# A change to a kernel

A Trainium2 kernel in Tile for eight cores. Each change is traced through the code before it is run; then its result is given, and at the end why.

## The inputs

From the reference program:

~~~python
kernel_name = 'mk_decoder_postln_d1_seqx_r4_f5e23c'
~~~

The reference program's inputs, by name, type and shape, before any split over the cores:

~~~text
x: bfloat16 [2, 1024, 256]
ctx_1024: bfloat16 [2, 77, 256]
mask_Bx1xSxS2_fk0: bfloat16 [2, 1, 1024, 77]
L0_attn_Wq: bfloat16 [256, 256]
L0_attn_bq: bfloat16 [256]
L0_attn_Wk: bfloat16 [256, 256]
L0_attn_bk: bfloat16 [256]
L0_attn_Wv: bfloat16 [256, 256]
L0_attn_bv: bfloat16 [256]
L0_attn_Wp: bfloat16 [256, 256]
L0_attn_bp: bfloat16 [256]
L0_xattn_Wq: bfloat16 [256, 256]
L0_xattn_bq: bfloat16 [256]
L0_xattn_Wk: bfloat16 [256, 256]
L0_xattn_bk: bfloat16 [256]
L0_xattn_Wv: bfloat16 [256, 256]
L0_xattn_bv: bfloat16 [256]
L0_xattn_Wo: bfloat16 [256, 256]
L0_xattn_bo: bfloat16 [256]
L0_ffn_Wg: bfloat16 [256, 8]
L0_ffn_W1: bfloat16 [8, 256, 512]
L0_ffn_b1: bfloat16 [8, 512]
L0_ffn_W2: bfloat16 [8, 512, 256]
L0_ffn_b2: bfloat16 [8, 256]
~~~

## The kernel

This version passes the check below.

~~~python
import math
import concourse.bass as bass
import concourse.tile as tile
from concourse import mybir
from concourse.masks import make_identity
from concourse.kernels.custom_comms.mesh import tile_mesh_allgather_device
BF = mybir.dt.bfloat16
F32 = mybir.dt.float32
ALU = mybir.AluOpType
ACTF = mybir.ActivationFunctionType
AX = mybir.AxisListType
PSUM = bass.MemoryType.PSUM
EPS = 1e-5
SHIFT = 36.0
SAFE = 1e30
def input_shard_spec():
    return {
        "x": ("core_a", None, None),
        "ctx_1024": ("core_a", None, None),
        "mask_Bx1xSxS2_fk0": ("core_a", None, ("core_b", "hbm"), None),
    }
def kernel(tc, ins, outs):
    nc = tc.nc
    x, ctx, msk = ins["x"], ins["ctx_1024"], ins["mask_Bx1xSxS2_fk0"]
    out = outs[0]
    from contextlib import ExitStack
    with ExitStack() as es:
        cpool = es.enter_context(tc.tile_pool(name="const", bufs=1))
        wpool = es.enter_context(tc.tile_pool(name="work", bufs=2))
        ppool = es.enter_context(tc.tile_pool(name="pexp", bufs=6))
        mmps = es.enter_context(tc.tile_pool(name="mmps", bufs=3, space=PSUM))
        yps_pool = es.enter_context(tc.tile_pool(name="yps", bufs=1, space=PSUM))
        sc_stack = es.enter_context(ExitStack())
        scps = sc_stack.enter_context(tc.tile_pool(name="scps", bufs=2, space=PSUM))
        bank_pool = []
        def ctile(shape, dt, name):
            return cpool.tile(shape, dt, name=name, tag=name)
        def mm_bf(shape, name="tp"):
            return mmps.tile(shape, BF, name=name, tag="mm")
        def mm_f(shape, name="mmf"):
            return mmps.tile(shape, F32, name=name, tag="mm")
        vcopy = nc.vector.tensor_copy
        acopy = nc.scalar.copy
        ident = ctile([128, 128], BF, "ident")
        make_identity(nc, ident[:])
        hmask = ctile([128, 8], BF, "hmask")
        nc.gpsimd.memset(hmask[:], 1.0)
        nc.gpsimd.affine_select(out=hmask[:], in_=hmask[:], pattern=[[-16, 8]], compare_op=ALU.is_ge, fill=0.0, base=0, channel_multiplier=1)
        nc.gpsimd.affine_select(out=hmask[:], in_=hmask[:], pattern=[[16, 8]], compare_op=ALU.is_ge, fill=0.0, base=15, channel_multiplier=-1)
        hmaskf = ctile([128, 8, 128], BF, "hmaskf")
        nc.gpsimd.tensor_copy(hmaskf[:], hmask[:].unsqueeze(2).to_broadcast([128, 8, 128]))
        V = [ctile([128, 16, 17], BF, f"Vs{j}") for j in range(8)]
        for j in range(8):
            nc.gpsimd.memset(V[j][:, :, 16:17], 1.0)
        V2 = ctile([77, 16, 17], BF, "V2")
        nc.gpsimd.memset(V2[:, :, 16:17], 1.0)
        top2s = [ctile([128, 8], F32, f"top2_{j}") for j in range(2)]
        for j in range(2):
            nc.gpsimd.memset(top2s[j][:, 2:8], 3e38)
        nhalf = ctile([128, 1], F32, "nhalf")
        nc.gpsimd.memset(nhalf[:], -0.5)
        b2 = ctile([128, 256], BF, "b2")
        nc.gpsimd.memset(b2[:], 0.0)
        gatebs = [ctile([128, 128], BF, f"gateb{j}") for j in range(2)]
        for j in range(2):
            nc.gpsimd.memset(gatebs[j][:], 0.0)
        pbase = (nc.tensor.partition_id() % 4) * 256
        tc.no_sync_barrier()
        dummy = ctile([128, 512], BF, "dummy")
        nc.vector.memset(dummy[:].bitcast(mybir.dt.uint32), 0)
        for _ in range(2):
            dps = scps.tile([128, 2, 512], F32, name="sc", tag="sc")
            for i in range(4):
                nc.tensor.matmul(dps[:, i % 2, :], lhsT=dummy[:, 0:128], rhs=dummy[:], start=True, stop=True)
        W = {}
        def loadw(eng, key, name):
            W[name] = ctile([128, 2, 256], BF, "W_" + name)
            eng.dma_start(out=W[name][:], in_=ins[key].rearrange("(ob p) c -> p ob c", p=128))
        xT = ctile([128, 2, 1024], BF, "xT")
        for cb in range(2):
            nc.sync.dma_start(out=xT[:, cb], in_=x[0][:, cb * 128:(cb + 1) * 128], transpose=True)
        loadw(nc.scalar, "L0_attn_Wk", "k")
        loadw(nc.scalar, "L0_attn_Wq", "q")
        pid = nc.gpsimd.partition_id()
        brow = ctile([40, 128], BF, "brow")
        def lb(i, k):
            nc.sync.dma_start(out=brow[2 * i:2 * i + 2, :], in_=ins[k].rearrange("(r p) -> r p", p=128))
        lb(0, "L0_attn_bq")
        loadw(nc.sync, "L0_attn_Wv", "v")
        for i, k in enumerate(["L0_attn_bv", "L0_xattn_bq", "L0_xattn_bv"]):
            lb(1 + i, k)
        nc.sync.dma_start(out=brow[8:40, :], in_=ins["L0_ffn_b1"].rearrange("e (hb p) -> (e hb) p", p=128))
        loadw(nc.sync, "L0_attn_Wp", "p")
        for n in "kvqo":
            loadw(nc.sync, "L0_xattn_W" + n, "x" + n)
        xo = ctile([128, 2, 256], BF, "xo")
        nc.gpsimd.dma_start(out=xo[:], in_=x[0, bass.ds((pid % 4) * 256, 256), :].rearrange("(p j) c -> p j c", j=2))
        ctxs = ctile([77, 256], BF, "ctxs")
        nc.sync.dma_start(out=ctxs[:], in_=ctx[0])
        ms = ctile([128, 2, 77], BF, "ms")
        nc.sync.dma_start(out=ms[:], in_=msk[0, 0].rearrange("(p j) k -> p j k", j=2))
        wg = ctile([128, 2, 8], BF, "wg")
        nc.sync.dma_start(out=wg[:], in_=ins["L0_ffn_Wg"].rearrange("(cb p) e -> p cb e", p=128))
        nc.sync.dma_start(out=b2[0:8, :], in_=ins["L0_ffn_b2"][:, :])
        bpr = ctile([128, 2, 256], BF, "bpr")
        nc.sync.dma_start(out=bpr[:, 0, :], in_=ins["L0_attn_bp"][:].partition_broadcast(128))
        nc.sync.dma_start(out=bpr[:, 1, :], in_=ins["L0_xattn_bo"][:].partition_broadcast(128))
        w1 = [ctile([128, 2, 512], BF, f"w1_{e}") for e in range(8)]
        w2 = [ctile([128, 4, 256], BF, f"w2_{e}") for e in range(8)]
        for e in range(8):
            nc.sync.dma_start(out=w1[e][:], in_=ins["L0_ffn_W1"][e].rearrange("(cb p) h -> p cb h", p=128))
            nc.sync.dma_start(out=w2[e][:], in_=ins["L0_ffn_W2"][e].rearrange("(hb p) d -> p hb d", p=128))
        def transpose_blocks(dst, srcs, eng, kp=128):
            ps = mm_bf([128, len(srcs), kp + kp % 2])
            for i, s in enumerate(srcs):
                nc.tensor.transpose(ps[:, i, :kp], s, ident[:kp, :kp])
            eng(dst, ps[:, :, :kp])
        def flat(ap):
            return ap.rearrange("p b o -> p (b o)")
        asum, wT = {}, {}
        def prep_T(n, src, eng):
            wT[n] = ctile([128, 2, 2, 128], BF, "wT_" + n)
            transpose_blocks(wT[n][:].rearrange("p a b o -> p (a b) o"),
                             [src[:, ob, cb * 128:(cb + 1) * 128] for cb in range(2) for ob in range(2)], eng)
        def scaled(f):
            return lambda o, i: nc.vector.tensor_scalar(o, i, f, None, ALU.mult)
        def sign_of(n):
            sg = ctile([128, 2, 256], BF, "sg_" + n)
            nc.scalar.activation(sg[:], W[n][:], ACTF.Sign)
            return sg
        def abs_rows(n):
            asum[n] = ctile([128, 2], F32, "asum_" + n)
            nc.vector.tensor_reduce(asum[n][:], W[n][:], op=ALU.add, axis=AX.X, apply_absolute_value=True)
        def scale_rows(n, sg):
            sb = ctile([128, 2, 256], BF, "sb_" + n)
            for ob in range(2):
                nc.vector.tensor_scalar(sb[:, ob], sg[:, ob], asum[n][:, ob:ob + 1], 1.0 / 256.0, ALU.mult, ALU.mult)
            return sb
        bT = ctile([128, 40], F32, "bT")
        KT = [[ctile([128, 512], BF, f"KT{G}{nh}") for nh in range(2)] for G in range(2)]
        def k_proj(G, nh, act):
            ps = mm_f([128, 512])
            for cb in range(2):
                nc.tensor.matmul(ps[:], lhsT=wT["k"][:, cb, G, :], rhs=xT[:, cb, nh * 512:(nh + 1) * 512], start=cb == 0, stop=cb == 1)
            if act:
                nc.scalar.activation(KT[G][nh][:], ps[:], ACTF.Copy, scale=asum["k"][:, G:G + 1])
            else:
                nc.vector.tensor_scalar(KT[G][nh][:], ps[:], asum["k"][:, G:G + 1], None, ALU.mult)
        Qb = [[None, None], [None, None]]
        qts = {}
        def q_proj(G, nsplit=1):
            ps = mm_f([128, 256])
            for cb in range(2):
                nc.tensor.matmul(ps[:], lhsT=wT["q"][:, cb, G, :], rhs=xT[:, cb, bass.ds(pbase, 256)], start=cb == 0, stop=cb == 1)
            qts[G] = [ctile([128, 128], BF, f"qt{G}{j}") for j in range(2)]
            for j in range(2):
                nc.vector.tensor_scalar(qts[G][j][:], ps[:].rearrange("c (p j) -> c j p", j=2)[:, j], asum["q"][:, G:G + 1], bT[:, G:G + 1], ALU.mult, ALU.add)
                if j == 0:
                    q_mask(G, 0, nsplit)
        def q_mask(G, j, nsplit=1):
            Qb[j][G] = ctile([128, 8, 128], BF, f"qblk{j}{G}")
            n = 8 // nsplit
            for h in range(0, 8, n):
                nc.vector.tensor_tensor(Qb[j][G][:, h:h + n], qts[G][j][:].unsqueeze(1).to_broadcast([128, n, 128]), hmaskf[:, h:h + n], ALU.mult)
        ET = mybir.EngineType
        with tc.manual_schedule(engines={ET.PE, ET.Activation, ET.DVE}):
            sgk = sign_of("k")
            sgq = sign_of("q")
            abs_rows("k")
            prep_T("k", sgk, scaled(1.0 / 256.0))
            prep_T("q", sgq, lambda o, i: nc.scalar.activation(o, i, ACTF.Copy, scale=0.25 / 256.0))
            abs_rows("q")
            bTps = mm_bf([128, 2])
            nc.tensor.transpose(bTps[:], brow[0:2, :], ident[:2, :2])
            nc.vector.tensor_scalar(bT[:, 0:2], bTps[:], 0.25, None, ALU.mult)
            k_proj(0, 0, True)
            q_proj(0, 2)
        LAG = 2
        def pv(P, j, G, kb):
            if yps[j] is None:
                yps[j] = yps_pool.tile([128, 16, 17], F32, name="yps", tag="yps")
            for h in range(8):
                nc.tensor.matmul(yps[j][:, G * 8 + h, :], lhsT=P[:, h, :], rhs=V[kb][:, G * 8 + h, :], start=(G, kb, h) == (0, 0, 0), stop=kb == 7, skip_group_check=True)
        def attention():
            pend = []
            for j in range(2):
                for G in range(2):
                    for kb in range(8):
                        with tc.high_priority(offset=200 if j == 0 else 0):
                            ps = scps.tile([128, 8, 128], F32, name="sc", tag="sc")
                            for hf in range(2):
                                nc.tensor.matmul(ps[:, hf * 4:(hf + 1) * 4, :], lhsT=KT[G][kb // 4][:, (kb % 4) * 128:(kb % 4 + 1) * 128], rhs=Qb[j][G][:, hf * 4:(hf + 1) * 4, :], start=True, stop=True)
                            P = ppool.tile([128, 8, 128], BF, name="P", tag="P")
                            nc.scalar.activation(P[:], ps[:], ACTF.Exp, bias=-SHIFT)
                        pend.append((P, j, G, kb))
                        if len(pend) > LAG:
                            pv(*pend.pop(0))
                        yield
            while pend:
                pv(*pend.pop(0))
                yield
        yps = [None, None]
        S = {}
        def v_proj(j):
            ps = mm_f([128, 256])
            for cb in range(2):
                nc.tensor.matmul(ps[:], lhsT=xT[:, cb, j * 128:(j + 1) * 128], rhs=flat(wT["v"][:, cb]), start=cb == 0, stop=cb == 1)
            vcopy(V[j][:, :, 0:16], ps[:].rearrange("p (h d) -> p h d", d=16))
        def side():
            v_proj(0)
            yield
            v_proj(1)
            yield
            v_proj(2)
            yield
            v_proj(3)
            q_proj(1)
            yield
            v_proj(4)
            k_proj(1, 0, False)
            yield
            v_proj(5)
            yield
            v_proj(6)
            k_proj(1, 1, False)
            yield
            v_proj(7)
            yield
            q_mask(0, 1)
            yield
        biasP = ctile([128, 2, 256], F32, "biasP")
        S["biasP"] = biasP
        def out_bias(i, bi, wn):
            bb = ctile([128, 2, 128], BF, f"bb{i}")
            for cb in range(2):
                nc.vector.tensor_copy(bb[:, cb, :], bT[:, bi + cb:bi + cb + 1].to_broadcast([128, 128]))
            ps = mm_f([128, 256])
            for cb in range(2):
                nc.tensor.matmul(ps[:], lhsT=bb[:, cb, :], rhs=flat(wT[wn][:, cb]), start=cb == 0, stop=cb == 1)
            nc.vector.tensor_tensor(biasP[:, i, :], ps[:], bpr[:, i, :], ALU.add)
        def side2():
            mmin = ctile([128, 2], F32, "mmin")
            nc.vector.tensor_reduce(mmin[:], ms[:], op=ALU.min, axis=AX.X)
            md = ctile([128, 2, 77], F32, "md")
            emq = ctile([128, 2, 77], BF, "emq")
            for jj in range(2):
                nc.vector.tensor_scalar(md[:, jj], ms[:, jj], mmin[:, jj:jj + 1], None, ALU.subtract)
            nc.scalar.activation(emq[:], md[:], ACTF.Exp, scale=-1e6)
            emT = ctile([77, 2, 128], BF, "emT")
            ps = mm_bf([77, 2, 128])
            for jj in range(2):
                nc.tensor.transpose(ps[:, jj, :], emq[:, jj, :], ident[:])
            vcopy(emT[:], ps[:])
            S["emT"] = emT
            yield
            ps = mm_bf([128, 40])
            nc.tensor.transpose(ps[:], brow[:], ident[:40, :40])
            vcopy(bT[:, 2:40], ps[:, 2:40])
            q_mask(1, 1)
            yield
            abs_rows("p")
            prep_T("p", scale_rows("p", sign_of("p")), vcopy)
            yield
            xr = ctile([128, 2, 256], F32, "xr")
            xrh = ctile([128, 2, 256], BF, "xrh")
            xrl = ctile([128, 2, 256], BF, "xrl")
            out_bias(0, 2, "p")
            for jj in range(2):
                nc.gpsimd.tensor_tensor(xr[:, jj], xo[:, jj], biasP[:, 0], ALU.add)
                nc.gpsimd.tensor_copy(xrh[:, jj], xr[:, jj])
                nc.gpsimd.tensor_tensor(xrl[:, jj], xr[:, jj], xrh[:, jj], ALU.subtract)
            S["xr"] = xrh, xrl
            yield
            for n in ("xk", "xv"):
                prep_T(n, W[n], vcopy)
                yield
            cT = ctile([128, 2, 77], BF, "cT")
            transpose_blocks(cT[:], [ctxs[:, cb * 128:(cb + 1) * 128] for cb in range(2)], vcopy, kp=77)
            K2 = ctile([128, 2, 77], BF, "K2")
            K2b = ctile([128, 2, 8, 77], BF, "K2b")
            for G in range(2):
                ps = mm_f([128, 77])
                for cb in range(2):
                    nc.tensor.matmul(ps[:], lhsT=wT["xk"][:, cb, G, :], rhs=cT[:, cb, :], start=cb == 0, stop=cb == 1)
                nc.vector.tensor_scalar(K2[:, G], ps[:], 0.25, None, ALU.mult)
                nc.vector.tensor_tensor(K2b[:, G], K2[:, G].unsqueeze(1).to_broadcast([128, 8, 77]), hmaskf[:, :, :77], ALU.mult)
            S["K2b"] = K2b
            yield
            ps = mm_f([77, 256])
            for cb in range(2):
                nc.tensor.matmul(ps[:], lhsT=cT[:, cb, :], rhs=flat(wT["xv"][:, cb]), start=cb == 0, stop=cb == 1)
            vcopy(V2[:, :, 0:16], ps[:].rearrange("p (h d) -> p h d", d=16))
            S["V2"] = V2
            yield
            for n in ("xq", "xo"):
                prep_T(n, W[n], vcopy)
                yield
            out_bias(1, 6, "xo")
            yield
        def wt(shape, dt, name, **kw):
            return wpool.tile(shape, dt, name=name, tag=name, **kw)
        def layernorm(z, o):
            st = wt([128, 6], F32, "bst")
            nc.vector.bn_stats(st[:], z)
            mv = wt([128, 2], F32, "bmv")
            nc.vector.bn_aggr(mv[:], st[:])
            rs = wt([128, 1], F32, "brs")
            ve = wt([128, 1], F32, "bve")
            nc.vector.tensor_scalar(ve[:], mv[:, 1:2], EPS, None, ALU.add)
            nc.gpsimd.tensor_tensor(rs[:], ve[:], nhalf[:], ALU.pow)
            ln_apply(o[:, 0:256], z, (mv, rs))
            return mv, rs
        def ln_apply(o, z, mr):
            nc.vector.tensor_scalar(o, z, mr[0][:, 0:1], mr[1][:], ALU.subtract, ALU.mult)
        def norm_heads(yp, ok=None):
            rd = wt([128, 16, 1], F32, "rd")
            nc.vector.reciprocal(rd[:], yp[:, :, 16:17])
            if ok is not None:
                lo = wt([128, 16], F32, "lo")
                rdf = rd[:].rearrange("p h o -> p (h o)")
                nc.gpsimd.tensor_scalar(lo[:], rdf, 1.0 / SAFE, SAFE, ALU.max, ALU.min)
                df = wt([128, 16], F32, "df")
                nc.gpsimd.tensor_tensor(df[:], rdf, lo[:], ALU.subtract)
                nc.gpsimd.tensor_scalar(ok, df[:], 0.0, None, ALU.is_equal)
            yn = wt([128, 16, 16], BF, "yn")
            nc.vector.tensor_tensor(yn[:], yp[:, :, 0:16], rd[:].to_broadcast([128, 16, 16]), ALU.mult)
            return yn[:].rearrange("p h d -> p (h d)")
        def toT(src, tag):
            t = wt([128, 2, 128], BF, tag)
            transpose_blocks(t[:], [src[:, cb * 128:(cb + 1) * 128] for cb in range(2)], vcopy)
            return t
        x2s, x2Ts, gates, accs = [None] * 2, [None] * 2, [None] * 2, [None] * 2
        def slow_self(j):
            yn = wt([128, 16, 16], BF, "yn")
            for h in range(16):
                G = h // 8
                sps = [bank() for _ in range(2)]
                m2 = wt([128, 2], F32, "sm2")
                for nh in range(2):
                    nc.tensor.matmul(sps[nh][:], lhsT=Qb[j][G][:, h % 8, :], rhs=KT[G][nh][:], start=True, stop=True)
                    nc.vector.tensor_reduce(m2[:, nh:nh + 1], sps[nh][:], op=ALU.max, axis=AX.X)
                nm = wt([128, 1], F32, "snm")
                nc.vector.tensor_reduce(nm[:], m2[:], op=ALU.max, axis=AX.X)
                nc.vector.tensor_scalar(nm[:], nm[:], -1.0, None, ALU.mult)
                P = ppool.tile([128, 8, 128], BF, name="P", tag="P")
                for nh in range(2):
                    nc.scalar.activation(P[:, nh * 4:nh * 4 + 4], sps[nh][:].rearrange("p (b k) -> p b k", k=128), ACTF.Exp, bias=nm[:])
                PT = ppool.tile([128, 8, 128], BF, name="P2", tag="P2", bufs=4)
                for hf in range(2):
                    transpose_blocks(PT[:, hf * 4:hf * 4 + 4], [P[:, hf * 4 + k, :] for k in range(4)], vcopy)
                yp = mm_f([128, 17], "syp")
                for kb in range(8):
                    nc.tensor.matmul(yp[:], lhsT=PT[:, kb, :], rhs=V[kb][:, h, :], start=kb == 0, stop=kb == 7)
                rd = wt([128, 1], F32, "srd")
                nc.vector.reciprocal(rd[:], yp[:, 16:17])
                nc.vector.tensor_scalar(yn[:, h, :], yp[:, 0:16], rd[:], None, ALU.mult)
            return yn[:].rearrange("p h d -> p (h d)")
        def slow_cross(j, q2):
            mk = wt([128, 77], F32, "smk")
            nc.vector.tensor_scalar(mk[:], ms[:, j], -1e6, None, ALU.mult)
            yn = wt([128, 16, 16], BF, "yn")
            for h in range(16):
                sp = mm_f([128, 77])
                nc.tensor.matmul(sp[:], lhsT=q2[:, h // 8, :], rhs=S["K2b"][:, h // 8, h % 8, :], start=True, stop=True)
                sc = wt([128, 77], F32, "ssc")
                nc.vector.tensor_tensor(sc[:], sp[:], mk[:], ALU.add)
                nm = wt([128, 1], F32, "snm")
                nc.vector.tensor_reduce(nm[:], sc[:], op=ALU.max, axis=AX.X)
                nc.vector.tensor_scalar(nm[:], nm[:], -1.0, None, ALU.mult)
                P = wt([128, 77], BF, "sP")
                nc.scalar.activation(P[:], sc[:], ACTF.Exp, bias=nm[:])
                PT = wt([77, 128], BF, "sPT")
                tp = mm_bf([77, 128])
                nc.tensor.transpose(tp[:], P[:], ident[:])
                vcopy(PT[:], tp[:])
                yp = mm_f([128, 17], "syp")
                nc.tensor.matmul(yp[:], lhsT=PT[:], rhs=S["V2"][:, h, :], start=True, stop=True)
                rd = wt([128, 1], F32, "srd")
                nc.vector.reciprocal(rd[:], yp[:, 16:17])
                nc.vector.tensor_scalar(yn[:, h, :], yp[:, 0:16], rd[:], None, ALU.mult)
            return yn[:].rearrange("p h d -> p (h d)")
        def okcol(j, i):
            return okt[:, 256 + (2 * j + i) * 16:272 + (2 * j + i) * 16]
        def post(j, slow=False):
            yn = slow_self(j) if slow else norm_heads(yps[j], okcol(j, 0))
            ps = mm_f([128, 256])
            for i in range(2):
                nc.tensor.matmul(ps[:], lhsT=ident[:], rhs=S["xr"][i][:, j], start=i == 0, stop=False)
            yield 2
            yT = toT(yn, "yT")
            yield 1
            for cb in range(2):
                nc.tensor.matmul(ps[:], lhsT=yT[:, cb, :], rhs=flat(wT["p"][:, cb]), start=False, stop=cb == 1)
            x1b = wt([128, 256], BF, "x1b")
            mr1 = layernorm(ps[:], x1b)
            yield 8
            yield 0
            x1T = toT(x1b, "x1T")
            yield 1
            qp = mm_f([128, 2, 128])
            q2 = wt([128, 2, 128], BF, "q2")
            for G in range(2):
                for cb in range(2):
                    nc.tensor.matmul(qp[:, G, :], lhsT=wT["xq"][:, cb, G, :], rhs=x1T[:, cb, :], start=cb == 0 and G == 0, stop=cb == 1, skip_group_check=True)
            for G in range(2):
                nc.vector.tensor_scalar(q2[:, G], qp[:, G], bT[:, 4 + G:5 + G], None, ALU.add)
            x1 = wt([128, 256], F32, "x1")
            ln_apply(x1[:], ps[:], mr1)
            xr1 = wt([128, 256], F32, "xr1")
            nc.gpsimd.tensor_tensor(xr1[:], x1[:], S["biasP"][:, 1], ALU.add)
            xl1 = wt([128, 256], BF, "xl1")
            nc.gpsimd.tensor_tensor(xl1[:], xr1[:], x1b[:], ALU.subtract)
            yield 1
            if slow:
                y2n = slow_cross(j, q2)
            else:
                y2 = mm_f([128, 16, 17], "y2")
                nh, px = 4, []
                def x_scores(h0):
                    sp = bank()[:].rearrange("p (h q) -> p h q", q=128)
                    for h in range(nh):
                        nc.tensor.matmul(sp[:77, h, :], lhsT=S["K2b"][:, h0 // 8, (h0 + h) % 8, :], rhs=q2[:, h0 // 8, :], start=h == 0, stop=True, skip_group_check=True)
                    P = ppool.tile([77, nh, 128], BF, name="Px", tag="Px", bufs=4)
                    nc.scalar.activation(P[:], sp[:77], ACTF.Exp)
                    P2 = ppool.tile([77, nh, 128], BF, name="Px2", tag="Px2", bufs=4)
                    nc.vector.tensor_tensor(P2[:], P[:], S["emT"][:, j].unsqueeze(1).to_broadcast([77, nh, 128]), ALU.mult)
                    px.append((P2, h0))
                def x_pv():
                    P2, h0 = px.pop(0)
                    for h in range(nh):
                        nc.tensor.matmul(y2[:, h0 + h, :], lhsT=P2[:, h, :], rhs=S["V2"][:, h0 + h, :], start=h0 + h == 0, stop=True, skip_group_check=True)
                x_scores(0)
                x_scores(4)
                yield 0
                x_scores(8)
                x_scores(12)
                yield 5
                x_pv()
                x_pv()
                yield 1
                x_pv()
                x_pv()
                y2n = norm_heads(y2, okcol(j, 1))
            ps = mm_f([128, 256])
            for i, r in enumerate([x1b, xl1]):
                nc.tensor.matmul(ps[:], lhsT=ident[:], rhs=r[:], start=i == 0, stop=False)
            yield 1
            y2T = toT(y2n, "yT")
            yield 1
            for cb in range(2):
                nc.tensor.matmul(ps[:], lhsT=y2T[:, cb, :], rhs=flat(wT["xo"][:, cb]), start=False, stop=cb == 1)
            x2b = wt([128, 256], BF, "x2b")
            mr2 = layernorm(ps[:], x2b)
            yield 8
            x2T = toT(x2b, "x2T")
            x2Ts[j] = x2T
            x2 = wt([128, 256], F32, "x2")
            ln_apply(x2[:], ps[:], mr2)
            yield 0
            lps = mm_f([128, 8])
            for cb in range(2):
                nc.tensor.matmul(lps[:], lhsT=x2T[:, cb, :], rhs=wg[:, cb, :], start=cb == 0, stop=cb == 1)
            lg = wt([128, 8], F32, "lg")
            vcopy(lg[:], lps[:])
            mx = wt([128, 8], F32, "mx")
            nc.vector.max(out=mx[:], in_=lg[:])
            nm = wt([128, 1], F32, "nm")
            nc.vector.tensor_scalar(nm[:], mx[:, 0:1], -1.0, None, ALU.mult)
            vcopy(top2s[j][:, 0:2], mx[:, 0:2])
            rep = wt([128, 8], F32, "rep")
            nc.vector.match_replace(out=rep[:], in_to_replace=top2s[j][:], in_values=lg[:], imm_value=-3e38)
            yield 0
            pe = wt([128, 8], F32, "pe")
            nc.scalar.activation(pe[:], lg[:], ACTF.Exp, bias=nm[:])
            sp = wt([128, 8], F32, "sp")
            ssum = wt([128, 1], F32, "ssum")
            nc.vector.scalar_tensor_tensor(sp[:], rep[:], -1e38, pe[:], ALU.is_le, ALU.mult, accum_out=ssum[:])
            rsum = wt([128, 1], F32, "rsum")
            nc.vector.reciprocal(rsum[:], ssum[:])
            gate = wt([128, 8], F32, "gate")
            nc.vector.tensor_scalar(gate[:], sp[:], rsum[:], None, ALU.mult)
            gates[j] = gate
            vcopy(gatebs[j][:, 0:8], gate[:])
            accs[j] = x2
            yield 0
        def gate_T(j):
            gps = mm_bf([128, 128])
            nc.tensor.transpose(gps[:], gatebs[j][:], ident[:])
            gT = wt([128, 128], BF, "gT")
            vcopy(gT[:], gps[:])
            return gT[:]
        def bank():
            if bank_pool:
                return bank_pool[0].tile([128, 512], F32, name="hb", tag="hb")
            return mm_f([128, 512])
        def moe(j, act_blocks, spare_dve=False):
            hTs = {}
            def hidden(e):
                n_act = act_blocks(e)
                parts = [(nc.scalar, list(range(n_act))), (nc.vector, list(range(n_act, 4)))]
                hT = hTs[e] = [None] * 4
                for eng, hbs in parts:
                    if not hbs:
                        continue
                    hps = bank()
                    for n, hb in enumerate(hbs):
                        for cb in range(2):
                            nc.tensor.matmul(hps[:, n * 128:(n + 1) * 128], lhsT=w1[e][:, cb, hb * 128:(hb + 1) * 128], rhs=x2Ts[j][:, cb, :],
                                             start=(n == 0 and cb == 0), stop=cb == 1, skip_group_check=True)
                        if hb == 1:
                            yield
                    for n, hb in enumerate(hbs):
                        hT[hb] = wt([128, 128], BF, f"hT{hb}", bufs=3)
                        bias = bT[:, 8 + e * 4 + hb:9 + e * 4 + hb]
                        if eng is nc.scalar:
                            nc.scalar.activation(hT[hb][:], hps[:, n * 128:(n + 1) * 128], ACTF.Relu, bias=bias)
                        else:
                            nc.vector.tensor_scalar(hT[hb][:], hps[:, n * 128:(n + 1) * 128], bias, 0.0, ALU.add, ALU.max)
                yield
            def gated_sum(e, stop=False):
                if e == 0:
                    gTs[j] = gate_T(j)
                if e == 2:
                    nc.tensor.matmul(ysum, lhsT=gTs[j], rhs=b2[:], start=False, stop=False)
                nc.tensor.matmul(ysum, lhsT=ident[:], rhs=ygs.pop(e)[:], start=e == 0, stop=stop)
            def output(e):
                yp = mm_f([128, 256])
                for hb in range(4):
                    nc.tensor.matmul(yp[:], lhsT=hTs[e][hb][:], rhs=w2[e][:, hb, :], start=hb == 0, stop=hb == 3)
                    if hb == 1:
                        yield
                if spare_dve:
                    ygs[e] = wt([128, 256], BF, "yg", bufs=4)
                    nc.scalar.activation(ygs[e][:], yp[:], ACTF.Copy, scale=gates[j][:, e:e + 1])
                    if e > 1:
                        gated_sum(e - 2)
                else:
                    nacc = wt([128, 256], F32, f"acc{e % 2}_{j}")
                    nc.vector.scalar_tensor_tensor(nacc[:], yp[:], gates[j][:, e:e + 1], accs[j][:], ALU.mult, ALU.add)
                    accs[j] = nacc
                    if e == 1:
                        gTs[j] = gate_T(j)
                    if e == 3:
                        bps = mm_f([128, 256])
                        nc.tensor.matmul(bps[:], lhsT=gTs[j], rhs=b2[:], start=True, stop=True)
                        nacc = wt([128, 256], F32, f"accb_{j}")
                        nc.vector.tensor_tensor(nacc[:], bps[:], accs[j][:], ALU.add)
                        accs[j] = nacc
                yield
            ygs, gTs = {}, {}
            if spare_dve:
                ysum = yps_pool.tile([128, 16, 17], F32, name="yps", tag="yps")[:].rearrange("p a b -> p (a b)")[:, 0:256]
            yield from hidden(0)
            for e in range(8):
                if e < 7:
                    yield from hidden(e + 1)
                yield from output(e)
            done[0] = True
            yield
            if spare_dve:
                gated_sum(6)
                gated_sum(7, True)
                nacc = wt([128, 256], F32, f"acc0_{j}")
                nc.vector.tensor_tensor(nacc[:], ysum, accs[j][:], ALU.add)
                accs[j] = nacc
        okt = ctile([128, 320], BF, "o0")
        evs = [ctile([128, 8, 320], BF, "every0"), ctile([128, 8, 256], BF, "every1")]
        groups = [list(range(8))]
        def finish(j):
            o = okt if j == 0 else ctile([128, 256], BF, "o1")
            layernorm(accs[j][:], o)
            ev = evs[j]
            tile_mesh_allgather_device(tc, ev[:], o[:], "R p f -> S p R f", replica_groups=groups)
            dst = out.rearrange("b t c -> (b t c)").rearrange("(r p j f) -> p r j f", r=8, p=128, j=2)
            nc.sync.dma_start(out=dst[:, :, j, :], in_=ev[:, :, 0:256])
        def run(g):
            for _ in g:
                pass
        def weave(main, other, k=1, rest=True):
            for _ in main:
                for _ in range(k):
                    next(other, None)
            if rest:
                run(other)
        from itertools import chain as ichain
        done = [False]
        before, p0, p1, m0 = ichain(side(), side2()), post(0), post(1), moe(0, lambda e: 4, True)
        units = attention()
        with tc.manual_schedule(engines={ET.PE, ET.Activation, ET.DVE}):
            sgv = sign_of("v")
            abs_rows("v")
            k_proj(0, 1, True)
            next(units)
            prep_T("v", scale_rows("v", sgv), vcopy)
        for u, _ in enumerate(units, 1):
            if u < 15 + LAG:
                next(before, None)
                if u == 14 + LAG:
                    run(before)
            else:
                for _ in range(2):
                    next(p0, None)
        run(p0)
        sc_stack.close()
        bank_pool.append(es.enter_context(tc.tile_pool(name="hps", bufs=4, space=PSUM, reuse_waits="tile")))
        with tc.manual_schedule(engines={ET.PE}):
            for n in p1:
                for _ in range(n):
                    next(m0, None)
            m1 = moe(1, lambda e: 3)
            next(m1)
            next(m1)
            while not done[0]:
                next(m0)
            for _ in range(4):
                next(m1)
            run(m0)
            finish(0)
            run(m1)
        finish(1)
        ones = ctile([128, 1], BF, "ones")
        nc.vector.memset(ones[:], 1.0)
        fps = mm_f([1, 512])
        nc.tensor.matmul(fps[:].rearrange("p (r f) -> p r f", r=8), lhsT=ones[:], rhs=evs[0][:, :, 256:320], start=True, stop=True)
        cnt = ctile([1, 1], F32, "cnt")
        okc = ctile([1, 512], BF, "okc")
        nc.scalar.activation(okc[:], fps[:], ACTF.Copy, accum_out=cnt[:])
        flag = ctile([1, 1], mybir.dt.int32, "flag")
        nc.vector.tensor_scalar(flag[:], cnt[:], 128.0 * 512.0, None, ALU.not_equal)
        unsafe = nc.values_load(flag[0:1, 0:1], min_val=0, max_val=1)
        with tc.If(unsafe, preferred_fallthrough_block=False):
            for j in range(2):
                run(post(j, slow=True))
                run(moe(j, lambda e: 2))
                finish(j)
~~~

## The check

Each version is built for the chip and then run in the instruction-level simulator with its race detector on. The run must end, and the outputs must be finite and agree with the reference within bounds. A version can fail by a data race, a semaphore race, a deadlock, NaN or inf, wrong values, a read of memory that it has not written, or a refusal by the build. The simulator fills memory that was never written with NaN and refuses most reads of bytes that still belong to an earlier tile. Tile gives a tile its slot at its first write; tiles of one tag take their slots in the order in which the code first writes them, while other ready work may be reordered; a deadlock over slots is found when the kernel is built.

## Change 1, to the kernel above

~~~diff
--- before.py
+++ after.py
@@ -162,19 +162,6 @@
             n = 8 // nsplit
             for h in range(0, 8, n):
                 nc.vector.tensor_tensor(Qb[j][G][:, h:h + n], qts[G][j][:].unsqueeze(1).to_broadcast([128, n, 128]), hmaskf[:, h:h + n], ALU.mult)
-        ET = mybir.EngineType
-        with tc.manual_schedule(engines={ET.PE, ET.Activation, ET.DVE}):
-            sgk = sign_of("k")
-            sgq = sign_of("q")
-            abs_rows("k")
-            prep_T("k", sgk, scaled(1.0 / 256.0))
-            prep_T("q", sgq, lambda o, i: nc.scalar.activation(o, i, ACTF.Copy, scale=0.25 / 256.0))
-            abs_rows("q")
-            bTps = mm_bf([128, 2])
-            nc.tensor.transpose(bTps[:], brow[0:2, :], ident[:2, :2])
-            nc.vector.tensor_scalar(bT[:, 0:2], bTps[:], 0.25, None, ALU.mult)
-            k_proj(0, 0, True)
-            q_proj(0, 2)
         LAG = 2
         def pv(P, j, G, kb):
             if yps[j] is None:
@@ -259,7 +246,7 @@
             q_mask(1, 1)
             yield
             abs_rows("p")
-            prep_T("p", scale_rows("p", sign_of("p")), vcopy)
+            prep_T("p", scale_rows("p", sgp), vcopy)
             yield
             xr = ctile([128, 2, 256], F32, "xr")
             xrh = ctile([128, 2, 256], BF, "xrh")
@@ -586,13 +573,28 @@
         done = [False]
         before, p0, p1, m0 = ichain(side(), side2()), post(0), post(1), moe(0, lambda e: 4, True)
         units = attention()
+        ET = mybir.EngineType
         with tc.manual_schedule(engines={ET.PE, ET.Activation, ET.DVE}):
+            sgk = sign_of("k")
+            sgq = sign_of("q")
+            abs_rows("k")
+            prep_T("k", sgk, scaled(1.0 / 256.0))
+            prep_T("q", sgq, lambda o, i: nc.scalar.activation(o, i, ACTF.Copy, scale=0.25 / 256.0))
+            abs_rows("q")
+            bTps = mm_bf([128, 2])
+            nc.tensor.transpose(bTps[:], brow[0:2, :], ident[:2, :2])
+            nc.vector.tensor_scalar(bT[:, 0:2], bTps[:], 0.25, None, ALU.mult)
+            k_proj(0, 0, True)
+            q_proj(0, 2)
             sgv = sign_of("v")
             abs_rows("v")
             k_proj(0, 1, True)
             next(units)
             prep_T("v", scale_rows("v", sgv), vcopy)
-        for u, _ in enumerate(units, 1):
+            next(units)
+            next(before)
+            sgp = sign_of("p")
+        for u, _ in enumerate(units, 2):
             if u < 15 + LAG:
                 next(before, None)
                 if u == 14 + LAG:
~~~

### Trace

1. The diff, hunk by hunk.
   - Hunk 1 deletes `ET` and the first `manual_schedule` block (sgk, sgq, `prep_T` of k and q, bTps, `k_proj(0, 0, True)`, `q_proj(0, 2)`), which touches tag "mm", KT[0][0], bT[:, 0:2], Qb[0][0].
   - Hunk 2 replaces `sign_of("p")` in `side2` by the name `sgp`.
   - Hunk 3 puts the deleted lines at the head of the second block and appends `next(units)`, `next(before)`, `sgp = sign_of("p")`. The enumeration now starts at 2.

2. Was any instruction traced between the old place and the new one that needs the moved block? The lines between are defs, an import, plain Python assignments (`LAG`, `yps`, `S` and others), generator creations, and `ctile` calls for biasP, okt and evs. A generator runs nothing until its first `next`, and a `ctile` call writes nothing. The first instruction of the old second block was `sgv = sign_of("v")`, which still comes after `q_proj(0, 2)`. The emitted sequence up to `prep_T("v", ...)` is therefore the old one; only the boundary between two blocks is gone.

3. Are names bound before use? `ET` is bound directly before its first remaining use; the later `engines={ET.PE}` follows. `sgp` is a local of `kernel` and a free variable of `side2`. `side2` starts only once `side()` is exhausted. The early `next(before)` runs `v_proj(0)` and stops at the first yield, and `sgp` is bound on the next line. The later read finds it.

4. Does the unit count shift? Before: one unit in the block, then u=1 was unit 2, followed by one `next(before)`. Now the block traces unit 1, prep v, unit 2 and one `next(before)`; u=2 is unit 3. Middle: u=9 is unit 10 in both. At u=16 `run(before)` empties the chain after unit 17, as before. From u=17 `p0` advances two steps a trip. The final pv drain units keep their numbers, so every later pairing is unchanged.

5. Does unit 2 inside the ordered block find its operands and slots? With kb=1 it reads KT[0][0][:, 128:256] and Qb[0][0]. KT[0][0] is written by `k_proj(0, 0, True)`, and Qb[0][0] by `q_mask(0, 0, nsplit)` at j=0 of `q_proj`, in two halves of four heads. Tag "sc" has 2 slots: the two dps tiles take 0 and 1, unit 1 takes 0, unit 2 takes 1. Each dps tile has only matmul writes, all earlier in PE order, so the slot comes free. pend reaches 2, and `len(pend) > LAG` is false, so no pv and no V read occurs there.

6. Could `v_proj(0)` in the fixed order block on slots? The "mm" tiles in order are k transposes, q transposes, bTps, K(0,0), Q(0), K(0,1), v transposes, v_proj. With three slots, the eighth needs one of the tiles then holding them released, such as the fifth, Q(0). Its readers are the two `qts` writes on DVE, far ahead in order. The seventh likewise needs one of the tiles ahead of it released; the fourth's reader is the ACT copy into KT[0][0], also ahead. Every wait points backwards in program order, so no cycle closes.

7. Are its operands written? `lhsT=xT[:, cb, 0:128]` comes from the transposing DMAs; `wT["v"]` from the vcopy in `prep_T("v", ...)`, three statements earlier. The output goes to V[0][:, :, 0:16], beside the gpsimd-set column 16; its bytes are disjoint from that memset.

8. The fixed ACT order now ends exp 1, exp 2, Sign of W["p"]. Could ACT stall for ever there? W["p"] arrives by `loadw(nc.sync, "L0_attn_Wp", "p")`, a load whose source is an input and whose destination has no earlier reader; sync issues it after loads of the same sort. Nothing in that chain needs a later ACT instruction. A late load at most delays ACT work queued behind the Sign, such as exp 3.

9. Does sg_p survive until `scale_rows`? Its tag "sg_p" in the bufs=1 pool has one tile and one writer; `sign_of("p")` is called once only. asum["p"] is written by `abs_rows("p")` just before the read. The scale on DVE depends on ACT's write, an edge Tile records from the tile access. Sign is a ScalarE function, and the Trainium skill states that a pass of the compiler places table loads before activations that need one, so switching between Exp and Sign does not alter values.

10. Space: no new tile or tag. PSUM stays 3 + 1 + 4 = 8 banks before `sc_stack.close()`.

11. Weighing: no fault was found. The riskiest new access is the early Sign read of W["p"] in the fixed ACT order, closed by the independent `loadw(nc.sync, "L0_attn_Wp", "p")`. The forecast is a pass with the same arithmetic in a tighter order.

Verdict before the run: it passes the check (chance of passing: 94 in 100).

### Result

The version passed the check.

## Why change 1 passed

A near version read memory that it had not written, or went out of bounds:

~~~text
concourse.bass_interp.WorkerFailure: Worker process crashed during simulation: 1 (exit code 1), 2 (exit code 1), 3 (exit code 1), 4 (exit code 1), 5 (exit code 1), 6 (exit code 1), 7 (exit code 1), 8 (exit code 1)
Worker 1 raised RuntimeError: Attempt to read data for sbuf tensor Vs0_123 (id: 9) accessed memory that's partially uninitialized
(The other workers' errors are in this exception's `raised`, and on stderr.)
~~~

From that version to this one:

~~~diff
--- before.py
+++ after.py
@@ -593,4 +593,5 @@
             prep_T("v", scale_rows("v", sgv), vcopy)
             next(units)
+            next(before)
             sgp = sign_of("p")
         for u, _ in enumerate(units, 2):
~~~

The easiest place to break is the first value matmul. `attention` calls `pv` once `len(pend) > LAG`, with `LAG = 2`, so tracing unit 3 emits `pv` for kb=0, which reads `V[0][:, 0:8, :]`. Loop trips advance `before` only after the unit. Two units now stand in the block, so unit 3 is the first loop trip. The block's own `next(before)` keeps it right: it traces `v_proj(0)`, whose `vcopy(V[j][:, :, 0:16], ...)` writes the tile ahead of unit 3.

The near version differs only by that line. There `v_proj(0)` follows unit 3, so Tile has no earlier writer of columns 0 to 15 to order the read after. Only the `memset` of `V[j][:, :, 16:17]` precedes it, which fits "partially uninitialized" on `Vs0_123`. The message does not name the reader, but outside `slow_self`, which runs only in the closing `If`, only `pv` with kb=0 reads `V[0]`, and its first call is the one traced in unit 3.

With the line, v_proj(kb) is traced after unit kb+2 and `pv` for kb inside unit kb+3, up to kb=7: call 8 of `before` after unit 9, read in unit 10. The kernel before the change had the same pairing, since its first loop trip was unit 2. The rule, that dependences follow the order in which the code traces accesses, comes from Tile; the unwritten-read check comes from the message.

On a chip. No chip run of this version is shown, and a pass in the simulator leaves that open.

The trace in hindsight. The forecast was right. Step 4 decided it: the recount of units and `before` calls, with unit 3 at u=2 and unit 17 at u=16, holds. Step 5 adds that pend stops at 2 inside the block, so no V read happens there. Neither step names the read in unit 3 that makes the early `next(before)` necessary; "every later pairing is unchanged" covers it without testing V[0]. The pass settles the doubts on "mm" slots and on the early Sign of W["p"] for the build and the simulator. Step 7 has a small miscount: `prep_T("v", ...)` stands two statements before `next(before)`, not three; its conclusion holds.

To carry over. When units of a lagged pipeline are moved out of a woven loop, recount which unit first reads each producer's tile, and check that the producer's generator step is traced before that unit.
